# A change to a kernel

A Trainium2 kernel in Tile for eight cores. Each change is traced through the code before it is run; then its result is given, and at the end why.

## The inputs

From the reference program:

~~~python
kernel_name = 'mk_conv_seq_d2_conv_nchw128_84f03d'
~~~

The reference program's inputs, by name, type and shape, before any split over the cores:

~~~text
x: bfloat16 [4, 128, 64, 64]
L0_conv_norm_w: bfloat16 [128]
L0_conv_norm_b: bfloat16 [128]
L0_conv_qkv_w: bfloat16 [384, 128]
L0_conv_qkv_b: bfloat16 [384]
L0_conv_proj_w: bfloat16 [128, 128]
L0_conv_proj_b: bfloat16 [128]
L1_conv_w1: bfloat16 [128, 128, 3, 3]
L1_conv_alpha1: bfloat16 [1]
L1_conv_gamma1: bfloat16 [128]
L1_conv_beta1: bfloat16 [128]
L1_conv_w2: bfloat16 [128, 128, 3, 3]
L1_conv_alpha2: bfloat16 [1]
L1_conv_gamma2: bfloat16 [128]
L1_conv_beta2: bfloat16 [128]
~~~

## The kernel

This version passes the check below.

~~~python
import numpy as np
import concourse.bass as bass
from concourse import mybir
from concourse.kernels.custom_comms.operand import get_peer_info
from concourse.libnrt import PhysicalAddress, logical_to_physical_core_id
F32 = mybir.dt.float32
BF16 = mybir.dt.bfloat16
ACTF = mybir.ActivationFunctionType
ALU = mybir.AluOpType
NCHUNK = 4
CH = 512
NKB = 32
DV = 3072
EPS = 1e-5
GROUPS8 = [list(range(8))]
def input_shard_spec():
    return {"x": (("core_a", "core_b"), None, None, None)}
def _consts(nc):
    p = np.arange(128)
    ident = np.eye(128, dtype=np.float32)
    grp = (p[:, None] // 16 == p[None, :] // 16).astype(np.float32) / 16.0
    grpa = grp * (DV / 4096.0)
    grpb = grp / 4096.0
    sel = np.zeros((128, 3), np.float32)
    for r in range(8):
        sel[2 * r, 0] = -0.125
        sel[2 * r + 1, 1] = 0.125
        sel[2 * r, 2] = 0.125
    allc = np.concatenate([ident, grpa, grpb, sel], axis=1)
    return nc.inline_tensor(allc, name="const_pack")
def kernel(tc, ins, outs):
    nc = tc.nc
    x = ins["x"]
    out = outs[0]
    V, S, T, G = nc.vector, nc.scalar, nc.tensor, nc.gpsimd
    const_d = _consts(nc)
    mk_d = nc.inline_tensor(np.tile(np.array([[0.0, 1.0], [1.0, 0.0]], np.float32)[:, None, :], (1, 128, 1)), name="mk_tab")
    pid = nc.sync.partition_id()
    half_sp = pid % 2
    with (
        tc.sbuf_pool(name="persist", bufs=1) as pp,
        tc.sbuf_pool(name="work", bufs=2) as wp,
        tc.sbuf_pool(name="pexp", bufs=5) as ep,
        tc.psum_pool(name="ps", bufs=1) as ps,
    ):
        PE, POOL = mybir.EngineType.PE, mybir.EngineType.Pool
        xt = pp.tile([128, 4096], BF16, name="xt")
        xo = pp.tile([128, 2048], BF16, name="xo")
        xf = x[0].rearrange("c h w -> c (h w)")
        cpk = pp.tile([128, 387], F32, name="cpk")
        wqkv = pp.tile([128, 3, 128], BF16, name="wqkv")
        wproj = pp.tile([128, 128], BF16, name="wproj")
        vr = pp.tile([16, 128], BF16, name="vr")
        alr = pp.tile([1, 2], BF16, name="alr")
        mk = pp.tile([128, 2], F32, name="mk")
        w1r = pp.tile([128, 1152], BF16, name="w1r")
        w2r = pp.tile([128, 1152], BF16, name="w2r")
        def row(r, ap, eng=nc.gpsimd):
            eng.dma_start(out=vr[r : r + 1, :], in_=ap.rearrange("(o c) -> o c", o=1))
        for i in range(4):
            nc.sync.dma_start(out=xt[:, i * 1024 : (i + 1) * 1024], in_=xf[:, i * 1024 : (i + 1) * 1024])
        nc.sync.dma_start(out=cpk[:], in_=const_d[:, :])
        nc.sync.dma_start(out=wqkv[:], in_=ins["L0_conv_qkv_w"].rearrange("(t o) c -> o t c", t=3))
        row(0, ins["L0_conv_norm_w"])
        row(1, ins["L0_conv_norm_b"])
        nc.gpsimd.dma_start(out=vr[2:5, :], in_=ins["L0_conv_qkv_b"].rearrange("(t c) -> t c", t=3))
        xs = x[0, :, bass.ds(half_sp * 32, 32), :].rearrange("c h w -> c (h w)")
        nc.sync.dma_start(out=xo[:], in_=xs)
        row(5, ins["L0_conv_proj_b"])
        row(6, ins["L1_conv_gamma1"])
        row(7, ins["L1_conv_beta1"])
        row(8, ins["L1_conv_gamma2"])
        row(9, ins["L1_conv_beta2"])
        nc.gpsimd.dma_start(out=alr[:, 0:1], in_=ins["L1_conv_alpha1"].rearrange("(a o) -> a o", o=1))
        nc.gpsimd.dma_start(out=alr[:, 1:2], in_=ins["L1_conv_alpha2"].rearrange("(a o) -> a o", o=1))
        nc.sync.dma_start(out=wproj[:], in_=ins["L0_conv_proj_w"][:, :])
        nc.sync.dma_start(out=w1r[:], in_=ins["L1_conv_w1"].rearrange("o i a b -> o (i a b)"))
        nc.sync.dma_start(out=w2r[:], in_=ins["L1_conv_w2"].rearrange("o i a b -> o (i a b)"))
        nc.sync.dma_start(out=mk[:], in_=mk_d[bass.ds(half_sp, 1), :, :].rearrange("a p f -> (a p) f"))
        identf = cpk[:, 0:128]
        grpa = cpk[:, 128:256]
        grpb = cpk[:, 256:384]
        sel = cpk[0:16, 384:387]
        warm = pp.tile([1, 2], F32, name="warm")
        V.memset(warm[:], 0.0)
        S.activation(out=warm[:, 1:2], in_=warm[:, 0:1], func=ACTF.Exp)
        ones = pp.tile([128, 32], BF16, name="ones")
        V.memset(ones[:], 1.0)
        onesr = pp.tile([1, 128], BF16, name="onesr")
        V.memset(onesr[:], 1.0)
        mhalf = pp.tile([128, 1], F32, name="mhalf")
        V.memset(mhalf[:], -0.5)
        ident = pp.tile([128, 128], BF16, name="ident")
        S.copy(out=ident[:], in_=identf)
        def psa(nm="sa"):
            return ps.tile([128, 2048], F32, name=nm, tag="sa")
        def psb(nm="sb"):
            return ps.tile([128, 1024], F32, name=nm, tag="sb")
        def misc(nm="misc"):
            return ps.tile([128, 512], F32, name=nm, tag="misc")
        st = pp.tile([128, 6, 6], F32, name="st")
        mea = pp.tile([128, 2], F32, name="mea")
        meb = pp.tile([128, 2], F32, name="meb")
        junk = pp.tile([128, 1024], BF16, name="junk")
        for i, s0 in enumerate((0, 512, 1024, 2560, 3072, 3584)):
            V.bn_stats(out=st[:, i, :], in_=xt[:, s0 : s0 + 512])
        S.activation(out=junk[:], in_=xt[:, 1536:2560], func=ACTF.Copy, accum_out=meb[:, 0:1])
        S.activation(out=junk[:], in_=xt[:, 1536:2560], func=ACTF.Square, accum_out=meb[:, 1:2])
        V.bn_aggr(out=mea[:], in_=st[:].rearrange("p a b -> p (a b)"))
        V.scalar_tensor_tensor(out=mea[:, 1:2], in0=mea[:, 0:1], scalar=mea[:, 0:1], in1=mea[:, 1:2], op0=ALU.mult, op1=ALU.add)
        wU = pp.tile([128, 640], BF16, name="wU")
        wS = pp.tile([128, 640], BF16, name="wS")
        wpT = pp.tile([128, 128], BF16, name="wpT")
        vf = pp.tile([128, 10], F32, name="vf")
        vb16 = pp.tile([128, 3], BF16, name="vb16")
        alf = pp.tile([128, 2], F32, name="alf")
        kT = [pp.tile([128, 4096], BF16, name=f"kT{p}") for p in range(2)]
        qT = [pp.tile([128, 2048], BF16, name=f"qT{p}") for p in range(2)]
        va = pp.tile([128, NKB, 128], BF16, name="va")
        qbias = pp.tile([128, 2], F32, name="qbias")
        gs = pp.tile([128, 2], F32, name="gs")
        gBb = pp.tile([128, 1], BF16, name="gBb")
        xpad = pp.tile([128, 68, 66], BF16, name="xpad")
        h1 = pp.tile([128, 34, 66], BF16, name="h1")
        cw = [pp.tile([128, 9, 128], BF16, name=f"cw{j}") for j in range(2)]
        qbs = [pp.tile([128, 1152], BF16, name=f"wqb{j}") for j in range(2)]
        qfs = [pp.tile([128, 1152], F32, name=f"wq{j}") for j in range(2)]
        pb = pp.tile([128, 1], F32, name="pb")
        bnp = pp.tile([128, 2, 4], F32, name="bnp")
        bst = [pp.tile([128, 5, 6], F32, name=f"bst{j}") for j in range(2)]
        y1 = [pp.tile([128, 512], F32, name=f"y1_{j}") for j in range(3)]
        gat = [pp.tile([128, 8, 512], BF16, name=f"gat{k}") for k in range(4)]
        def affine_tail(nv, negmean, rs, gamma, beta):
            V.tensor_scalar_mul(out=nv[:, 4:5], in0=rs, scalar1=gamma)
            V.scalar_tensor_tensor(out=nv[:, 5:6], in0=negmean, scalar=nv[:, 4:5], in1=beta, op0=ALU.mult, op1=ALU.add)
        with tc.manual_schedule(engines={PE}):
            mt = ps.tile([128, 1024], BF16, name="mt", tag="misc")
            for t in range(3):
                T.transpose(mt[:, t * 128 : (t + 1) * 128], wqkv[:, t, :], ident[:])
            for r in range(2):
                S.copy(
                    out=wU[:, 0:512].rearrange("c (tp r o) -> c r tp o", tp=4, r=2)[:, r],
                    in_=mt[:, 0:256].rearrange("c (tp o) -> c tp o", tp=4),
                )
            S.copy(out=wU[:, 512:640], in_=mt[:, 256:384])
            mv5 = ps.tile([128, 1024], BF16, name="mv5", tag="sb")
            T.transpose(mv5[:, 0:5], vr[0:5, :], ident[0:5, 0:5])
            V.tensor_copy(out=vf[:, 0:5], in_=mv5[:, 0:5])
            V.tensor_copy(out=vb16[:], in_=mv5[:, 2:5])
            qp = ps.tile([128, 512], F32, name="qp", tag="acc")
            for p in range(2):
                for r in range(2):
                    T.matmul(qp[64 * r : 64 * r + 64, p : p + 1], lhsT=ident[:, 64 * p : 64 * p + 64], rhs=vb16[:, 0:1], start=True, stop=True, tile_position=(0, 64 * r))
            qbp = pp.tile([128, 2], F32, name="qbp")
            V.tensor_copy(out=qbp[:], in_=qp[:, 0:2])
            gst = ps.tile([128, 512], F32, name="gst", tag="acc")
            T.matmul(gst[:, 0:2], lhsT=grpb, rhs=meb[:], start=True, stop=False)
            T.matmul(gst[:, 0:2], lhsT=grpa, rhs=mea[:], start=False, stop=True)
            V.tensor_copy(out=gs[:], in_=gst[:, 0:2])
            nvg = pp.tile([128, 6], F32, name="nvg")
            V.scalar_tensor_tensor(out=nvg[:, 0:1], in0=gs[:, 0:1], scalar=gs[:, 0:1], in1=gs[:, 1:2], op0=ALU.mult, op1=ALU.subtract)
            V.tensor_scalar(out=nvg[:, 1:2], in0=nvg[:, 0:1], scalar1=-1.0, scalar2=0.0, op0=ALU.mult, op1=ALU.max)
            V.tensor_scalar_add(out=nvg[:, 2:3], in0=nvg[:, 1:2], scalar1=EPS)
            G.tensor_tensor(out=nvg[:, 3:4], in0=nvg[:, 2:3], in1=mhalf[:], op=ALU.pow)
            V.tensor_scalar_mul(out=nvg[:, 4:5], in0=nvg[:, 3:4], scalar1=vf[:, 0:1])
            V.tensor_scalar_mul(out=wS[:, 256:640], in0=wU[:, 256:640], scalar1=nvg[:, 4:5])
            V.tensor_scalar_mul(out=wS[:, 0:256], in0=wU[:, 0:256], scalar1=nvg[:, 4:5])
            V.scalar_tensor_tensor(out=nvg[:, 0:1], in0=gs[:, 0:1], scalar=nvg[:, 4:5], in1=vf[:, 1:2], op0=ALU.mult, op1=ALU.subtract)
            V.tensor_scalar_mul(out=gBb[:], in0=nvg[:, 0:1], scalar1=-1.0)
            for t_ in gat:
                G.memset(t_[:], 0.0)
            G.memset(xpad[:, 0:36, :], 0.0)
            G.memset(h1[:], 0.0)
            def make_k(p, i, eng=None):
                m = misc()
                T.matmul(m[:], lhsT=wS[:, 256 + 128 * p : 384 + 128 * p], rhs=xt[:, i * 512 : (i + 1) * 512], start=True, stop=True)
                if eng is S:
                    S.copy(out=kT[p][:, i * 512 : (i + 1) * 512], in_=m[:])
                else:
                    V.tensor_copy(out=kT[p][:, i * 512 : (i + 1) * 512], in_=m[:])
                yield
            def make_q(p, i, tile=None):
                m = misc() if tile is None else tile
                T.matmul(m[:, 0:512], lhsT=wS[:, 128 * p : 128 * p + 128], rhs=xo[:, i * 512 : (i + 1) * 512], start=True, stop=True)
                V.tensor_scalar_add(out=qT[p][:, i * 512 : (i + 1) * 512], in0=m[:, 0:512], scalar1=qbias[:, p : p + 1])
                yield
            def make_v(i):
                m = misc()
                for j in range(4):
                    kb = 4 * i + j
                    T.matmul(m[:, j * 128 : (j + 1) * 128], lhsT=xt[:, kb * 128 : (kb + 1) * 128], rhs=wS[:, 512:640], start=True, stop=True)
                V.tensor_copy(out=va[:, 4 * i : 4 * i + 4, :], in_=m[:].rearrange("p (a b) -> p a b", a=4))
                yield
            def params():
                m = ps.tile([128, 1024], BF16, name="mt", tag="misc")
                T.transpose(m[:, 0:128], wproj[:], ident[:])
                T.transpose(m[:, 128:138], vr[0:10, :], ident[0:10, 0:10])
                V.tensor_copy(out=wpT[:], in_=m[:, 0:128])
                V.tensor_copy(out=vf[:, 5:10], in_=m[:, 133:138])
                yield
                m = misc()
                T.matmul(m[:, 0:1], lhsT=wU[:, 512:640], rhs=gBb[:], start=True, stop=True)
                T.matmul(m[:, 1:3], lhsT=onesr[:], rhs=alr[:], start=True, stop=True)
                vb = pp.tile([128, 1], BF16, name="vb")
                V.tensor_add(out=vb[:], in0=m[:, 0:1], in1=vf[:, 4:5])
                V.tensor_copy(out=alf[:], in_=m[:, 1:3])
                yield
                m = misc()
                T.matmul(m[:, 0:1], lhsT=wpT[:], rhs=vb[:], start=True, stop=True)
                V.tensor_add(out=pb[:], in0=m[:, 0:1], in1=vf[:, 5:6])
                V.reciprocal(out=bnp[:, :, 0], in_=alf[:])
                neg = pp.tile([128, 2], F32, name="neg")
                V.tensor_scalar_mul(out=neg[:], in0=bnp[:, :, 0], scalar1=-1.0)
                V.tensor_max(out=neg[:], in0=neg[:], in1=bnp[:, :, 0])
                V.tensor_mul(out=bnp[:, :, 1], in0=neg[:], in1=alf[:])
                V.tensor_mul(out=neg[:], in0=neg[:], in1=neg[:])
                V.tensor_scalar_mul(out=bnp[:, :, 2], in0=neg[:], scalar1=EPS)
                for j in range(2):
                    V.tensor_mul(out=bnp[:, j, 3:4], in0=bnp[:, j, 1:2], in1=vf[:, 6 + 2 * j : 7 + 2 * j])
                for j in range(2):
                    wr = (w1r, w2r)[j]
                    q = qfs[j]
                    E = V if j == 0 else G
                    E.tensor_scalar(out=q[:], in0=wr[:], scalar1=bnp[:, j, 0:1], scalar2=3.0, op0=ALU.mult, op1=ALU.min)
                    E.tensor_scalar(out=q[:], in0=q[:], scalar1=-4.0, scalar2=3072.0, op0=ALU.max, op1=ALU.add)
                    E.tensor_scalar(out=q[:], in0=q[:], scalar1=-3072.0, scalar2=12582912.0, op0=ALU.add, op1=ALU.add)
                    E.tensor_scalar(out=qbs[j][:], in0=q[:], scalar1=-12582912.0, scalar2=0.0, op0=ALU.add, op1=ALU.add)
                yield
            def conv_tr(j, taps):
                m = ps.tile([128, 1024], BF16, name="mt", tag="misc")
                for n, t in enumerate(taps):
                    T.transpose(m[:, n * 128 : (n + 1) * 128], qbs[j][:].rearrange("p (i t) -> p i t", t=9)[:, :, t], ident[:])
                V.tensor_copy(out=cw[j][:, taps[0] : taps[-1] + 1, :], in_=m[:, 0 : len(taps) * 128].rearrange("p (a b) -> p a b", b=128))
                yield
            def conv_taps(dst, j, src, r0, nr):
                for t in range(9):
                    kh, kw = t // 3, t % 3
                    T.matmul(dst, lhsT=cw[j][:, t, :], rhs=src[:, r0 + kh : r0 + kh + nr, kw : kw + 64], start=(t == 0), stop=(t == 8))
                    yield
            def conv1_piece(k):
                r0, nr = ((1, 6), (7, 8), (15, 8))[k]
                m = misc()
                yield from conv_taps(m[:, 0 : nr * 64], 0, xpad, r0 + 1, nr)
                V.bn_stats(out=bst[0][:, k, :], in_=m[:, 0 : nr * 64])
                V.tensor_copy(out=y1[k][:, 0 : nr * 64], in_=m[:, 0 : nr * 64])
            def proj(c):
                m = misc()
                T.matmul(m[:], lhsT=wpT[:], rhs=atc[c][:], start=True, stop=True)
                resid(c, m, 0, 512)
                yield
            def resid(c, m, lo, n):
                r0 = 2 + 8 * c + lo // 64
                V.scalar_tensor_tensor(
                    out=xpad[:, r0 : r0 + n // 64, 1:65],
                    in0=m[:, lo : lo + n].rearrange("p (a b) -> p a b", b=64),
                    scalar=pb[:],
                    in1=xo[:, c * 512 + lo : c * 512 + lo + n].rearrange("p (a b) -> p a b", b=64),
                    op0=ALU.add,
                    op1=ALU.add,
                )
            SC = 32.0 ** -0.5
            sweeps = [(c, p) for c in range(NCHUNK) for p in range(2)]
            units = [(s, kb) for s in range(8) for kb in range(NKB)]
            groups = []
            i = 0
            while i < len(units):
                n = 2 if len(groups) % 2 == 0 else 1
                groups.append(units[i : i + n])
                i += n
            NG = len(groups)
            s_t, p_t, acc, atc = {}, {}, {}, {}
            def emit_scores(g):
                t = psa() if g % 2 == 0 else psb()
                s_t[g] = t
                for n, (s, kb) in enumerate(groups[g]):
                    c, p = sweeps[s]
                    for h in range(2):
                        r = 64 * (kb % 2) + 32 * h
                        T.matmul(
                            t[:, (2 * n + h) * CH : (2 * n + h + 1) * CH],
                            lhsT=kT[p][r : r + 32, kb * 128 : (kb + 1) * 128],
                            rhs=qT[p][r : r + 32, c * CH : (c + 1) * CH],
                            start=True,
                            stop=True,
                        )
            def emit_exp(g):
                n = len(groups[g])
                w = 2048 if g % 2 == 0 else 1024
                nm = "pa" if g % 2 == 0 else "pb"
                pt = ep.tile([128, w], BF16, name=nm, tag=nm)
                p_t[g] = pt
                S.activation(out=pt[:, 0 : n * 1024], in_=s_t.pop(g)[:, 0 : n * 1024], func=ACTF.Exp, scale=SC)
            def emit_pv(g, n):
                pt = p_t[g]
                s, kb = groups[g][n]
                c, p = sweeps[s]
                if s not in acc:
                    acc[s] = ps.tile([128, 512], F32, name="acc", tag="acc")
                a = acc[s]
                for h in range(2):
                    hh = 2 * p + h
                    rv = 64 * p + 32 * h
                    ro = 64 * (1 - p) + 32 * h
                    rhs = pt[:, (2 * n + h) * CH : (2 * n + h + 1) * CH]
                    T.matmul(a[rv : rv + 32, :], lhsT=va[:, kb, 32 * hh : 32 * hh + 32], rhs=rhs, start=(kb == 0), stop=(kb == NKB - 1), tile_position=(0, rv))
                    T.matmul(a[ro : ro + 32, :], lhsT=ones[:], rhs=rhs, start=(kb == 0), stop=(kb == NKB - 1), tile_position=(0, ro))
                if kb == NKB - 1 and s < 7:
                    finish_sweep(s)
            def finish_sweep(s):
                c, p = sweeps[s]
                a = acc.pop(s)
                cp = wp.tile([128, 512], F32, name="cp", tag="cp")
                V.tensor_copy(out=cp[:], in_=a[:])
                rec = wp.tile([128, 512], F32, name="rec", tag="rec")
                lo, hi = 64 * p, 64 * (1 - p)
                if p == 0:
                    atc[c] = wp.tile([128, 512], BF16, name="at", tag="at")
                V.reciprocal(out=rec[lo : lo + 64, :], in_=cp[hi : hi + 64, :])
                V.tensor_mul(out=atc[c][lo : lo + 64, :], in0=cp[lo : lo + 64, :], in1=rec[lo : lo + 64, :])
                if p == 1:
                    add_bg(sched["t"] + 6500, proj(c))
                    add_bg(sched["t"] + 8500, conv1_piece(c))
            bg = []
            sched = {"t": 0.0}
            def add_bg(t, gen):
                bg.append([t, gen])
                bg.sort(key=lambda e: e[0])
            need = {}
            done = set()
            qbt = ps.tile([128, 512], F32, name="qbt", tag="acc")
            for p in range(2):
                T.matmul(qbt[:, p : p + 1], lhsT=wU[:, 128 * p : 128 * p + 128], rhs=gBb[:], start=True, stop=True)
            V.tensor_add(out=qbias[:], in0=qbt[:, 0:2], in1=qbp[:])
            for _ in make_k(0, 0, S):
                pass
            for _ in make_q(0, 0, psb()):
                pass
            sw_groups = {}
            for g, us in enumerate(groups):
                for u in us:
                    sw_groups[u] = g
            early = []
            for i in range(1, 8):
                early.append((sw_groups[(0, 4 * i)], make_k(0, i), None))
            for i in range(8):
                early.append((sw_groups[(0, 4 * i)] + 3, make_v(i), ("v", i)))
            early.append((sw_groups[(1, 0)], make_q(1, 0), None))
            for i in range(8):
                early.append((sw_groups[(1, 4 * i)], make_k(1, i), None))
            for i in range(1, 4):
                for p in range(2):
                    early.append((sw_groups[(2 * i + p, 0)], make_q(p, i), None))
            early.append((26, params(), None))
            for j in range(2):
                for k, taps in enumerate(([0, 1, 2, 3], [4, 5, 6, 7], [8])):
                    early.append(((36 if j == 0 else 70) + 3 * k, conv_tr(j, taps), None))
            early.sort(key=lambda e: e[0])
            SW, WV = 110.0, 427.0
            exp_end, act_t = {}, 0.0
            pvq = []
            t = 0.0
            misc_free = 900.0
            mode = None
            cur = None
            vdone = set()
            gs_next = 0
            exp_next = 0
            guard = 0
            while gs_next < NG or pvq:
                guard += 1
                WV = 427.0 if t < 25000 else 320.0
                assert guard < 20000
                ready_s = None
                if gs_next < NG:
                    ready_s = 0.0 if gs_next < 2 else exp_end[gs_next - 2] + 150
                urgent = early and gs_next < NG and early[0][0] <= gs_next and early[0][2] is None
                if urgent or (early and early[0][2] is not None and pvq and sw_groups[(0, 4 * early[0][2][1])] <= pvq[0][0] and pvq[0][0] < 30 and groups[pvq[0][0]][pvq[0][1]][0] == 0 and len(pvq) > 8):
                    t = max(t, misc_free) + WV + (SW if mode != "f" else 0)
                    mode = "f"
                    e = early.pop(0)
                    for _ in e[1]:
                        t += 30
                    if e[2]:
                        vdone.add(e[2][1])
                    misc_free = t + 850
                    continue
                lag_full = len(pvq) and gs_next < NG and (gs_next - pvq[0][0]) >= 8
                if ready_s is not None and ready_s <= t and not lag_full:
                    t += WV + (SW if mode != "s" else 0)
                    mode = "s"
                    emit_scores(gs_next)
                    emit_exp(gs_next)
                    nu = len(groups[gs_next])
                    act_t = max(act_t, t + 250) + (1024 * nu + 61) / 1.2
                    exp_end[gs_next] = act_t
                    pvq += [(gs_next, n) for n in range(nu)]
                    gs_next += 1
                    continue
                if ready_s is not None and ready_s - t < 150 and not lag_full:
                    t = ready_s
                    continue
                sched["t"] = t
                pv_ok = bool(pvq) and exp_end[pvq[0][0]] + 150 <= t
                if pv_ok:
                    s0, kb0 = groups[pvq[0][0]][pvq[0][1]]
                    if s0 == 0 and (kb0 // 4) not in vdone:
                        pv_ok = False
                bg_ok = cur is not None or (misc_free <= t and ((early and early[0][0] - gs_next < 8) or (bg and bg[0][0] <= t) or early))
                late = bool(bg) and bg[0][0] + 3000 <= t or cur is not None
                want_bg = bg_ok and (not pv_ok or len(pvq) < 7 or (early and early[0][0] - gs_next <= 5 and cur is None) or (late and mode != "f"))
                if want_bg:
                    if cur is None:
                        if bg and bg[0][0] <= t and not (early and (early[0][0] - gs_next <= 5 or early[0][0] <= 42)):
                            cur = [bg.pop(0)[1], None]
                        elif early:
                            e = early.pop(0)
                            cur = [e[1], e[2]]
                    if cur is not None:
                        t += WV + (SW if mode != "f" else 0)
                        mode = "f"
                        steps = next(cur[0], "end")
                        if steps == "end":
                            t -= WV
                            if cur[1]:
                                vdone.add(cur[1][1])
                            cur = None
                            misc_free = t + 850
                        continue
                if pv_ok:
                    t += WV + (SW if mode != "p" else 0)
                    mode = "p"
                    sched["t"] = t
                    emit_pv(*pvq.pop(0))
                    continue
                cands = [v for v in (ready_s, exp_end[pvq[0][0]] + 150 if pvq else None, misc_free if (early or bg) else None, bg[0][0] if bg else None) if v is not None and v > t]
                t = min(cands) if cands else t + 100
            if cur is not None:
                for _ in cur[0]:
                    pass
            for e in early:
                for _ in e[1]:
                    pass
            for e in bg:
                for _ in e[1]:
                    pass
            c, p = sweeps[7]
            a = acc.pop(7)
            rec = wp.tile([128, 512], F32, name="rec", tag="rec")
            lo, hi = 64 * p, 64 * (1 - p)
            m = psb("plast")
            halo_s = pp.tile([128, 256], BF16, name="halo_s")
            halo_r = pp.tile([128, 8, 256], BF16, name="halo_r")
            G.tensor_copy(out=halo_s[:, 0:128].rearrange("p (a b) -> p a b", a=2), in_=xpad[:, 2:4, 1:65])
            for n, (q0, w) in enumerate(((384, 128), (192, 192), (0, 192))):
                V.reciprocal(out=rec[lo : lo + 64, q0 : q0 + w], in_=a[hi : hi + 64, q0 : q0 + w])
                V.tensor_mul(out=atc[c][lo : lo + 64, q0 : q0 + w], in0=a[lo : lo + 64, q0 : q0 + w], in1=rec[lo : lo + 64, q0 : q0 + w])
                T.matmul(m[:, q0 : q0 + w], lhsT=wpT[:], rhs=atc[c][:, q0 : q0 + w], start=True, stop=True)
                resid(c, m, q0, w)
                if n == 0:
                    V.tensor_copy(out=halo_s[:, 128:256].rearrange("p (a b) -> p a b", a=2), in_=xpad[:, 32:34, 1:65])
            with tc.collective(replica_groups=GROUPS8, shared_outs=[halo_r[:]], sems=1) as cc:
                (recv,) = cc.sems
                inc = cc.remote_dma_broadcast_einops(halo_r[:], halo_s[:], remote_sem=recv, repeat="R p f -> S p R f")
                cc.wait_inc(recv, inc, acquire=[halo_r[:]])
            pidv = nc.vector.partition_id()
            partner = (pidv // 2) * 2 + (1 - pidv % 2)
            m3 = misc("m3")
            for _ in conv_taps(m3[:], 0, xpad, 24, 8):
                pass
            V.bn_stats(out=bst[0][:, 3, :], in_=m3[:])
            V.tensor_scalar_mul(
                out=xpad[:, 0:2, 1:65],
                in0=halo_r[:, bass.ds(partner, 1), 128:256].rearrange("p o (a b) -> p (o a) b", a=2),
                scalar1=mk[:, 0:1],
            )
            V.tensor_scalar_mul(
                out=xpad[:, 34:36, 1:65],
                in0=halo_r[:, bass.ds(partner, 1), 0:128].rearrange("p o (a b) -> p (o a) b", a=2),
                scalar1=mk[:, 1:2],
            )
            edge = ps.tile([128, 512], F32, name="edge", tag="acc")
            for t_ in range(9):
                kh, kw = t_ // 3, t_ % 3
                T.matmul(edge[:, 0:256], lhsT=cw[0][:, t_, :], rhs=xpad[:, kh : kh + 64, :].rearrange("p (e a) b -> p e a b", e=2)[:, :, 0:2, kw : kw + 64], start=(t_ == 0), stop=(t_ == 8))
            V.bn_stats(out=bst[0][:, 4, :], in_=edge[:, 64:192])
            def bn_exchange(j, npieces, bank):
                gamma, beta, eps = bnp[:, j, 3:4], vf[:, 7 + 2 * j : 8 + 2 * j], bnp[:, j, 2:3]
                bmv = pp.tile([128, 2], F32, name=f"bmv{j}")
                V.bn_aggr(out=bmv[:], in_=bst[j][:, 0:npieces, :].rearrange("p a b -> p (a b)"))
                V.scalar_tensor_tensor(out=bmv[:, 1:2], in0=bmv[:, 0:1], scalar=bmv[:, 0:1], in1=bmv[:, 1:2], op0=ALU.mult, op1=ALU.add)
                T.transpose(bank[0:2, 0:128], bmv[:], identf)
                ssend = pp.tile([2, 128], F32, name=f"ssend{j}")
                V.tensor_copy(out=ssend[:], in_=bank[0:2, 0:128])
                srecv = pp.tile([16, 128], F32, name=f"srecv{j}")
                with tc.collective(replica_groups=GROUPS8, shared_outs=[srecv[:]], sems=1) as cc:
                    (recv,) = cc.sems
                    inc = cc.remote_dma_broadcast_einops(srecv[:], ssend[:], remote_sem=recv, repeat="R p f -> S (R p) f")
                    cc.wait_inc(recv, inc, acquire=[srecv[:]])
                T.matmul(bank[:, 128:131], lhsT=srecv[:], rhs=sel, start=True, stop=True)
                g2 = pp.tile([128, 3], F32, name=f"g2_{j}")
                V.tensor_copy(out=g2[:], in_=bank[:, 128:131])
                nv = pp.tile([128, 6], F32, name=f"nv{j}")
                V.scalar_tensor_tensor(out=nv[:, 0:1], in0=g2[:, 0:1], scalar=g2[:, 2:3], in1=g2[:, 1:2], op0=ALU.mult, op1=ALU.add)
                V.tensor_scalar(out=nv[:, 1:2], in0=nv[:, 0:1], scalar1=0.0, scalar2=eps, op0=ALU.max, op1=ALU.add)
                G.tensor_tensor(out=nv[:, 3:4], in0=nv[:, 1:2], in1=mhalf[:], op=ALU.pow)
                affine_tail(nv, g2[:, 0:1], nv[:, 3:4], gamma, beta)
                return nv
            nv = bn_exchange(0, 5, psb("bnx0"))
            A1, B1 = nv[:, 4:5], nv[:, 5:6]
            abm = pp.tile([128, 4], F32, name="abm")
            V.tensor_scalar_mul(out=abm[:, 0:2], in0=nv[:, 4:6], scalar1=mk[:, 0:1])
            V.tensor_scalar_mul(out=abm[:, 2:4], in0=nv[:, 4:6], scalar1=mk[:, 1:2])
            def rows3(ap):
                return ap.rearrange("p (a b) -> p a b", b=64)
            S.activation(out=h1[:, 2:8, 1:65], in_=rows3(y1[0][:, 0:384]), func=ACTF.Relu, scale=A1, bias=B1)
            hz = wp.tile([128, 512], BF16, name="hz", tag="hz")
            V.tensor_scalar(out=hz[:], in0=y1[1][:], scalar1=A1, scalar2=B1, op0=ALU.mult, op1=ALU.add)
            V.tensor_scalar_max(out=h1[:, 8:16, 1:65], in0=rows3(hz[:]), scalar1=0.0)
            S.activation(out=h1[:, 1:33:31, 1:65], in_=rows3(edge[:, 64:192]), func=ACTF.Relu, scale=A1, bias=B1)
            S.activation(out=h1[:, 0:1, 1:65], in_=rows3(edge[:, 0:64]), func=ACTF.Relu, scale=abm[:, 0:1], bias=abm[:, 1:2])
            S.activation(out=h1[:, 16:24, 1:65], in_=rows3(y1[2][:]), func=ACTF.Relu, scale=A1, bias=B1)
            S.activation(out=h1[:, 33:34, 1:65], in_=rows3(edge[:, 192:256]), func=ACTF.Relu, scale=abm[:, 2:3], bias=abm[:, 3:4])
            S.activation(out=h1[:, 24:32, 1:65], in_=rows3(m3[:]), func=ACTF.Relu, scale=A1, bias=B1)
            c2s = psa("c2s")
            b2 = [psb("c2b")[:, 0:512], c2s[:, 0:512], ps.tile([128, 512], F32, name="c2c", tag="acc")[:], misc("c2d")[:]]
            for i in range(4):
                for _ in conv_taps(b2[i], 1, h1, 8 * i, 8):
                    pass
                V.bn_stats(out=bst[1][:, i, :], in_=b2[i])
            nv = bn_exchange(1, 4, c2s[:, 512:1024])
            A2, B2 = nv[:, 4:5], nv[:, 5:6]
            fin = [pp.tile([128, 512], BF16, name=f"fin{k}") for k in range(4)]
            for i in range(4):
                tmp = wp.tile([128, 512], F32, name="ftmp", tag="ftmp")
                V.scalar_tensor_tensor(out=rows3(tmp[:]), in0=rows3(b2[i]), scalar=A2, in1=xpad[:, 2 + 8 * i : 10 + 8 * i, 1:65], op0=ALU.mult, op1=ALU.add)
                S.activation(out=fin[i][:], in_=tmp[:], func=ACTF.Relu, bias=B2)
            with tc.collective(replica_groups=GROUPS8, shared_outs=[g_[:] for g_ in gat], sems=4) as cc:
                sems = cc.sems
                for arm in tc.SwitchCoreId([POOL], n=128):
                    rank = arm.logical % 8
                    base = arm.logical - rank
                    def peer(r):
                        return PhysicalAddress.from_phys(logical_to_physical_core_id(base + r, arm.node_id_4), node_id=arm.node_id_4)
                    if rank == 0:
                        cc.wait_entry_barrier(synchronizes=[g_[:] for g_ in gat])
                        for k in range(4):
                            total = sum(bin(get_peer_info(peer(r), arm.pa).peer_dma_mask).count("1") for r in range(1, 8))
                            cc.wait_inc(sems[k], total, acquire=[gat[k][:]])
                    else:
                        info = get_peer_info(arm.pa, peer(0))
                        for k in range(4):
                            cc.remote_dma(gat[k][:, rank, :], fin[k][:], remote_sem=sems[k], pid=info.peer_pid, routing_id=info.peer_routing_id, dma_engine_mask=info.peer_dma_mask)
            of = out.rearrange("b c (g r) w -> c b g (r w)", g=8)
            for k in range(4):
                nc.sync.dma_start(out=of[:, 0, k, :], in_=fin[k][:])
            for k in range(4):
                for b in range(4):
                    eng = nc.sync if b % 2 == 0 else nc.scalar
                    lo_ = 1 if b == 0 else 0
                    eng.dma_start(
                        out=of[:, b, k + 4 * lo_ : 8 : 4, :],
                        in_=gat[k][:, 2 * b + lo_ : 2 * b + 2, :],
                    )
~~~

## The check

Each version is built for the chip and then run in the instruction-level simulator with its race detector on. The run must end, and the outputs must be finite and agree with the reference within bounds. A version can fail by a data race, a semaphore race, a deadlock, NaN or inf, wrong values, a read of memory that it has not written, or a refusal by the build. The simulator fills memory that was never written with NaN and refuses most reads of bytes that still belong to an earlier tile. Tile gives a tile its slot at its first write; tiles of one tag take their slots in the order in which the code first writes them, while other ready work may be reordered; a deadlock over slots is found when the kernel is built.

## Change 1, to the kernel above

~~~diff
--- before.py
+++ after.py
@@ -40,7 +40,7 @@
     with (
         tc.sbuf_pool(name="persist", bufs=1) as pp,
         tc.sbuf_pool(name="work", bufs=2) as wp,
-        tc.sbuf_pool(name="pexp", bufs=5) as ep,
+        tc.sbuf_pool(name="pexp", bufs=7) as ep,
         tc.psum_pool(name="ps", bufs=1) as ps,
     ):
         PE, POOL = mybir.EngineType.PE, mybir.EngineType.Pool
@@ -133,7 +133,7 @@
         def affine_tail(nv, negmean, rs, gamma, beta):
             V.tensor_scalar_mul(out=nv[:, 4:5], in0=rs, scalar1=gamma)
             V.scalar_tensor_tensor(out=nv[:, 5:6], in0=negmean, scalar=nv[:, 4:5], in1=beta, op0=ALU.mult, op1=ALU.add)
-        with tc.manual_schedule(engines={PE}):
+        with tc.manual_schedule(engines={PE, POOL}):
             mt = ps.tile([128, 1024], BF16, name="mt", tag="misc")
             for t in range(3):
                 T.transpose(mt[:, t * 128 : (t + 1) * 128], wqkv[:, t, :], ident[:])
@@ -197,14 +197,14 @@
                 T.transpose(m[:, 128:138], vr[0:10, :], ident[0:10, 0:10])
                 V.tensor_copy(out=wpT[:], in_=m[:, 0:128])
                 V.tensor_copy(out=vf[:, 5:10], in_=m[:, 133:138])
-                yield
+                yield "evac"
                 m = misc()
                 T.matmul(m[:, 0:1], lhsT=wU[:, 512:640], rhs=gBb[:], start=True, stop=True)
                 T.matmul(m[:, 1:3], lhsT=onesr[:], rhs=alr[:], start=True, stop=True)
                 vb = pp.tile([128, 1], BF16, name="vb")
                 V.tensor_add(out=vb[:], in0=m[:, 0:1], in1=vf[:, 4:5])
                 V.tensor_copy(out=alf[:], in_=m[:, 1:3])
-                yield
+                yield "evac"
                 m = misc()
                 T.matmul(m[:, 0:1], lhsT=wpT[:], rhs=vb[:], start=True, stop=True)
                 V.tensor_add(out=pb[:], in0=m[:, 0:1], in1=vf[:, 5:6])
@@ -350,10 +350,10 @@
             for i in range(1, 4):
                 for p in range(2):
                     early.append((sw_groups[(2 * i + p, 0)], make_q(p, i), None))
-            early.append((26, params(), None))
+            early.append((46, params(), None))
             for j in range(2):
                 for k, taps in enumerate(([0, 1, 2, 3], [4, 5, 6, 7], [8])):
-                    early.append(((36 if j == 0 else 70) + 3 * k, conv_tr(j, taps), None))
+                    early.append(((58 if j == 0 else 76) + 4 * k, conv_tr(j, taps), None))
             early.sort(key=lambda e: e[0])
             SW, WV = 110.0, 427.0
             exp_end, act_t = {}, 0.0
@@ -368,12 +368,12 @@
             guard = 0
             while gs_next < NG or pvq:
                 guard += 1
-                WV = 427.0 if t < 25000 else 320.0
+                WV = 427.0 if t < 110000 else 350.0
                 assert guard < 20000
                 ready_s = None
                 if gs_next < NG:
                     ready_s = 0.0 if gs_next < 2 else exp_end[gs_next - 2] + 150
-                urgent = early and gs_next < NG and early[0][0] <= gs_next and early[0][2] is None
+                urgent = gs_next < NG and any(e[0] <= gs_next and e[2] is None for e in early)
                 if urgent or (early and early[0][2] is not None and pvq and sw_groups[(0, 4 * early[0][2][1])] <= pvq[0][0] and pvq[0][0] < 30 and groups[pvq[0][0]][pvq[0][1]][0] == 0 and len(pvq) > 8):
                     t = max(t, misc_free) + WV + (SW if mode != "f" else 0)
                     mode = "f"
@@ -384,7 +384,7 @@
                         vdone.add(e[2][1])
                     misc_free = t + 850
                     continue
-                lag_full = len(pvq) and gs_next < NG and (gs_next - pvq[0][0]) >= 8
+                lag_full = len(pvq) and gs_next < NG and (gs_next - pvq[0][0]) >= 12
                 if ready_s is not None and ready_s <= t and not lag_full:
                     t += WV + (SW if mode != "s" else 0)
                     mode = "s"
@@ -405,12 +405,12 @@
                     s0, kb0 = groups[pvq[0][0]][pvq[0][1]]
                     if s0 == 0 and (kb0 // 4) not in vdone:
                         pv_ok = False
-                bg_ok = cur is not None or (misc_free <= t and ((early and early[0][0] - gs_next < 8) or (bg and bg[0][0] <= t) or early))
+                bg_ok = (cur is not None and misc_free <= t) or (cur is None and misc_free <= t and ((early and early[0][0] - gs_next < 8) or (bg and bg[0][0] <= t) or early))
                 late = bool(bg) and bg[0][0] + 3000 <= t or cur is not None
-                want_bg = bg_ok and (not pv_ok or len(pvq) < 7 or (early and early[0][0] - gs_next <= 5 and cur is None) or (late and mode != "f"))
+                want_bg = bg_ok and (not pv_ok or len(pvq) < 7 or (early and early[0][0] - gs_next <= 8 and cur is None) or (late and mode != "f"))
                 if want_bg:
                     if cur is None:
-                        if bg and bg[0][0] <= t and not (early and (early[0][0] - gs_next <= 5 or early[0][0] <= 42)):
+                        if bg and bg[0][0] <= t and not (early and (early[0][0] - gs_next <= 5 or early[0][0] <= 67)):
                             cur = [bg.pop(0)[1], None]
                         elif early:
                             e = early.pop(0)
@@ -419,6 +419,8 @@
                         t += WV + (SW if mode != "f" else 0)
                         mode = "f"
                         steps = next(cur[0], "end")
+                        if steps == "evac":
+                            misc_free = t + 1200
                         if steps == "end":
                             t -= WV
                             if cur[1]:
~~~

### Trace

**Step 1, the diff in order.**
- `pexp` goes from 5 to 7 slots per tag (`pa`, `pb`), SBUF.
- `manual_schedule` covers PE and POOL, so Pool instructions in the block keep code order.
- `params()` yields `"evac"` twice. It uses tag `misc` and writes `wpT`, `vf`, `alf`, `pb`, `qbs`.
- The `params` key goes from 26 to 46. The `conv_tr` keys become 58, 62, 66 and 76, 80, 84.
- `WV` is 427 until t=110000, then 350.
- `urgent` looks at any entry of `early`.
- The lag limit goes from 8 to 12.
- `bg_ok` makes a paused `cur` wait for `misc_free`. The window 5 becomes 8, and the threshold 42 becomes 67.
- `"evac"` sets `misc_free = t + 1200`.

**Step 2, space.** One `pa` is 2048 x 2 = 4096 B and one `pb` is 2048 B, so two more of each add 12288 B. Totals per partition:
- `persist`: about 140800 B, with `gat` 32768, `kT` 16384, `xpad` 8992, `qfs` 9216, `qT` and `va` 8192 each.
- `work`: `cp`, `rec`, `ftmp` 4096 each, `at`, `hz` 2048 each, so 16384 B.
- `pexp`: 7 x 6144 = 43008 B.

The sum is about 200200 B. The Trainium skill's SBUF page gives about 208 KiB usable, 212992 B. Some 12.5 KiB stays free.

**Step 3, does lag 12 overrun the `pexp` slots?** `emit_scores(gs_next)` runs only when `gs_next - pvq[0][0]` is at most 11, so 12 groups are live with the new one: 6 `pa` and 6 `pb`, against 7 each. With oldest group 30, group 41 is admitted and group 42 is held. The slot of group g-14 was last read by PV matmuls already placed earlier on PE. Closed. The bank tags `sa` (4), `sb` (2), `misc` (1) and `acc` (1) still fill 8 banks.

**Step 4, Pool in code order.** Pool's sequence is the `nvg` pow, the memsets of `gat`, `xpad[:, 0:36]`, `h1`, the j=1 quantization, the `halo_s` copy, the collectives, and the `nv` pow. Could one wait on something issued later on Pool? The pow needs `nvg[:, 2:3]`, from V before it. The quantization needs `bnp`, written just above it by V. The halo copy needs `xpad` rows 2:4 from `proj(0)`. Each source precedes its reader in code, and Pool reads no PSUM. The chained Pool operations are elementwise on the same partitions, so the skill's warning about different Q7 cores does not bite. How the collective places its ready signals is not printed.

**Step 5, order of producers in `early`.** Three units fill two groups. The `make_q` keys are 21, 42, 64, 85, 106, 128, 149; the last `make_k(1,·)` is 40. Sorted near the change: 42 q, 46 params, 58, 62 `conv_tr(0)`, 64 q, 66 `conv_tr(0)`, 76, 80, 84 `conv_tr(1)`, 85 q.
Can `conv_tr(0)` be emitted before `params` has written `qbs`? The background path takes a new entry only with `cur is None`. The urgent path could overtake a paused `params`, but needs `gs_next >= 58`. `params` starts by about 38, and its two pauses cost about 1200 each, about three groups in all. It ends well before 58.
Can `proj` or `conv1_piece` come before `wpT` or `cw[0]`? `early[0][0] <= 67` bars background work until 66 is popped, and `cur is None` means it also finished. Closed.

**Step 6, the new `urgent`.** The list is sorted, so if any entry is due the head is due too. The new case is a `v` at the head with a due k or q behind it. The `v` runs first, and `vdone.add` follows. `make_v` evacuates its tile before its yield, so no bank is left open.

**Step 7, which generator holds `misc` across a yield?** `make_k`, `make_q`, `make_v`, `proj`, `conv_tr` and each stage of `params` finish their reads before yielding. Only `conv1_piece` does not: `conv_taps` yields after each of nine matmuls, and `bn_stats` and the copy come on the tenth `next`. If `urgent` fires in between, the popped entry writes another `misc` tile on PE, with bufs=1, while the remaining taps of the old tile stand later on PE. That would be a slot deadlock. Nothing in `urgent` tests `cur`. The question is whether a piece ends before the next key.

**Step 8, piece 0.** Up to group 85 PE time is tight. A pair costs about 2575 on PE against (2048+61)/1.2 + (1024+61)/1.2 = 2661 on ACT, so early work keeps the lag near 12. Sweep 1 ends with unit 63 (group 42), at `gs_next` near 54. `proj(0)` is due 6500 later and `conv1_piece(0)` 8500 later, each late after 3000 more. At about 1500 per group they start near 60 and 62. Key 66 was popped near 58, so the head is 76. A background step follows each s or p step after which no scores step is ready and allowed, so ten steps pass in 7 to 10 groups, ending by about 73. That is before 76.

**Step 9, piece 1.** Time 110000 falls near group 73 to 80, after which a step costs 460 and a pair has about 471 spare. The lag shrinks, and sweep 3 (unit 127, group 84) ends at `gs_next` about 91 to 95. If `proj(1)` falls due after 98, key 106 is popped at 98 by `<= 8`, and the head is 128: wide room. If it falls due before 98, `proj` is preferred, and the piece may start near 99 with distance 6 or 7. With 350 per step and about three steps per pair, ten steps take about 6.7 groups, fewer once `len(pvq) < 7` allows consecutive steps. The margin is thin, and the hand estimate cannot settle it to one group.

**Step 10, piece 2.** Sweep 5 ends with group 127. By then the queue has drained towards `len(pvq) < 7`, which pops 149 ahead of need. The piece then meets an empty `early`.

**Step 11, `work` tiles and loop end.** `at` has two slots. `atc[2]` is first written at the end of sweep 4 (unit 159), after `proj(0)` near group 60. `atc[3]` follows `proj(1)` by tens of groups. A paused `cur` with `misc_free > t` still advances: with nothing else, `t + 100` applies. The leftover loops run `cur`, then `early`, then `bg`.

**Step 12, weighing.** Space, `pexp` depth, producer order and Pool order hold. The riskiest access is the `misc` tile held open by `conv1_piece` against `urgent`. The start condition `early[0][0] - gs_next <= 5` together with the `<= 8` window mostly closes it, with piece 1 near key 106 the narrow spot. A build deadlock there is the main alternative. The forecast is that the pieces finish in time and the version passes.

Verdict before the run: it passes the check (chance of passing: 70 in 100).

### Result

The version passed the check.

## Why change 1 passed

A near version read memory that it had not written, or went out of bounds:

~~~text
concourse.bass_interp.WorkerFailure: Worker process crashed during simulation: 1 (exit code 1), 2 (exit code 1), 3 (exit code 1), 4 (exit code 1), 5 (exit code 1), 6 (exit code 1), 7 (exit code 1), 8 (exit code 1)
Worker 1 raised RuntimeError: Attempt to read data for sbuf tensor kT1_171 (id: 32) accessed memory that's uninitialized
(The other workers' errors are in this exception's `raised`, and on stderr.)
~~~

From that version to this one:

~~~diff
--- before.py
+++ after.py
@@ -374,5 +374,5 @@
                 if gs_next < NG:
                     ready_s = 0.0 if gs_next < 2 else exp_end[gs_next - 2] + 150
-                urgent = early and gs_next < NG and early[0][0] <= gs_next and early[0][2] is None
+                urgent = gs_next < NG and any(e[0] <= gs_next and e[2] is None for e in early)
                 if urgent or (early and early[0][2] is not None and pvq and sw_groups[(0, 4 * early[0][2][1])] <= pvq[0][0] and pvq[0][0] < 30 and groups[pvq[0][0]][pvq[0][1]][0] == 0 and len(pvq) > 8):
                     t = max(t, misc_free) + WV + (SW if mode != "f" else 0)
~~~

The weak place is the order of producers in `early`. `v` tile 7 has key 18 + 3 = 21. `make_q(1, 0)` and `make_k(1, 0)` also have key `sw_groups[(1, 0)]` = 21, but are appended later. The stable sort puts the `v` first.

The near version's `urgent` tested only `early[0]` and demanded `early[0][2] is None`. A `v` at the head therefore hid every due k or q behind it. The other trigger needs the `pvq` head at group 18 or later for this `v`. The lag limit of 12 lets scores of group 21 go out with the `pvq` head as low as 10. `emit_scores(21)` then reads `kT[p]` with p = 1 before `make_k(1, 0)` is emitted. The message names `kT1_171` as uninitialized. It names no instruction, so group 21 is the likely first reader.

The new `any(e[0] <= gs_next and e[2] is None for e in early)` fires for hidden entries. It pops the head each time until no due k or q remains, before any scores of that group. The rule comes from the code: a producer must be emitted before its reader, and this Python loop alone fixes that order.

The parent has the head-only test too. There the lag limit of 8 and its pacing likely protected it: scores of group 21 need the `pvq` head at 14 or later. The exact schedule was not run.

On a chip. No chip run of this version is shown, and a pass in the simulator leaves that open.

The trace in hindsight. The forecast was right. Step 6 came closest: it saw "a `v` at the head with a due k or q behind it" and that the `v` runs first. It never said that the old test would let scores read unwritten `kT` or `qT`, so the purpose of the changed line was missed. Step 12 ranked the `misc` tile held by `conv1_piece` as the riskiest access instead. Steps 8, 9 and 10 rested on estimated times. The pass settles their doubt for this schedule: no `misc` slot deadlock was found at build. The `urgent` path still does not test `cur`, so that protection rests on the start condition and on timing.

To carry over. When a hand-written scheduler keeps in one sorted list some producers whose readers it holds back until they are done (here `v`, through `vdone`) and others whose readers it does not hold back (here k and q), and the allowed run-ahead grows, check that a due entry of the second kind is forced even when one of the first kind, perhaps with an equal key, stands at the head.
